# A change to a kernel

A Trainium2 kernel in raw Bass. Each change is traced through the code before it is run; then its result is given, and at the end why.

## The inputs

From the reference program:

~~~python
kernel_name = 'mk_gnn_resnorm_d2_gnn_r32_7c126a'
~~~

The reference program's inputs, by name, type and shape:

~~~text
x: float32 [3125, 128]
src: int32 [53125]
dst: int32 [53125]
edge_type_32: int32 [53125]
edge_weight1: float32 [53125, 1]
L0_gnn_W: float32 [128, 128]
L0_gnn_b: float32 [128]
L0_gnn_gamma: float32 [128]
L0_gnn_beta: float32 [128]
L1_gnn_weight: float32 [8, 128, 128]
L1_gnn_w_comp: float32 [32, 8]
L1_gnn_bias_param: float32 [128]
~~~

## The kernel

This version passes the check below. Parts that the changes do not touch are left out, as marked.

~~~python
from contextlib import ExitStack
import concourse.bass as bass
import numpy as np
from concourse import mybir
F32 = mybir.dt.float32
BF16 = mybir.dt.bfloat16
FP16 = mybir.dt.float16
I32 = mybir.dt.int32
ALU = mybir.AluOpType
ACT = mybir.ActivationFunctionType
AX_X = mybir.AxisListType.X
P = 128
EPS = 1e-5
def gnn_kernel(nc, x, src, dst, etype, eweight, w0, b0, gamma, beta, w1, wcomp, b1, out, xs_dram, x1_dram):
    N, D = x.shape
    E = src.shape[0]
    K = w1.shape[0]
    R = wcomp.shape[0]
    assert D == P
    UNIT = 32
    TILES = -(-E // (UNIT * P)) * UNIT
    HB = -(-N // P)
    NTAIL = N - (HB - 1) * P
    NPAD = HB * P
    WIN = 12
    LAST_BASE = NPAD - WIN
    PASSES = -(-N // WIN) + 1
    KEYS = HB * WIN
    BATCH = 18
    GB = 8
    NB = TILES // (BATCH + GB)
    SPAN = BATCH + GB
    BW = BATCH * WIN
    TG = -(-TILES // P)
    TLAST = TILES - (TG - 1) * P
    FULL_ROWS = E // P - (TG - 1) * P
    REST = E % P
    HALF = 8
    RING = 2 * HALF
    QUAD = 4
    NQ = RING // QUAD
    RINGS = TILES // RING
    PICKS = (HALF - 1, RING - 2)
    STEPS = RINGS + 1
    GROUPS = P // R
    GT = TILES // GROUPS
    CT = 8
    CHUNKS = GT // CT
    CW = CT * GROUPS * K
    TYPE_SLOTS = 3
    EARLY = 7
    X1_PARTS = 3
    QH = -(-HB // 4)
    ADD_STEPS = 13
    assert HB == 4 * (QH - 1) + 1
    assert NQ == 4 and RINGS * RING == TILES and (TILES - RING + PICKS[1] + 1) * P <= E
    assert PICKS[0] // QUAD == 1 and PICKS[1] // QUAD == 3 and len(PICKS) == 2
    assert NB * SPAN == TILES and NB % 2 == 0
    assert GT % CT == 0 and CW <= 512 and TLAST == 32 and 0 < REST
    with ExitStack() as ctx:
        def sb(name, shape, dt):
            return ctx.enter_context(nc.sbuf_tensor(name, shape, dt))
        def ps(name, shape, dt=F32):
            return ctx.enter_context(nc.psum_tensor(name, shape, dt))
        def sem(name):
            return ctx.enter_context(nc.semaphore(name))
# ... lines 67 to 76 left out
        X = sb("X", [P, HB, D], F32)
# ... lines 78 to 106 left out
        OHS = 2 * BATCH
        stage0 = sb("stage0", [P, 2, 2, BATCH], F32)
        sum0 = sb("sum0", [P, NPAD], F32)
        late = sb("late", [P, NPAD + K * RING * WIN], F32)
        sum1 = late[:, 0:NPAD]
        def inside(space, at, dt, *dims):
            words = -(-int(np.prod(dims)) * (4 if dt in (F32, I32) else 2) // 4)
            assert at + words <= space.shape[1]
            names = "abcd"[:len(dims)]
            view = space[:, at:at + words].bitcast(dt).rearrange(
                f"p ({' '.join(names)}) -> p {' '.join(names)}", **dict(zip(names, dims)))
            return view, at + words
        Xparts = sb("Xparts", [P, HB, 3, D], BF16)
        Xp = [Xparts[:, :, i, :] for i in range(3)]
        G0w, at = inside(late, 0, F32, 2 * GB, 3 * D // 2)
        G0, at = inside(late, 0, BF16, 2 * GB, 3, D)
        idx0 = sb("idx0", [P, 2, GB], I32)
        ohw0 = sb("ohw0", [P, 2, GB, WIN], BF16)
        oh_src = sb("oh_src", [P, OHS, P], BF16)
        keys_room = sb("keys_room", [P, OHS * KEYS // 2], F32)
# ... lines 127 to 132 left out
        ITEMS = TG * WIN
        hist_lo = oh_key[:, :, :].rearrange("p s k -> p (s k)")[:, 0:ITEMS * P].rearrange("p (q n) -> p q n", n=P)
        Y_all = sb("Y", [P, HB * D], F32)
        Y = Y_all[:, :].rearrange("p (h f) -> p h f", h=HB)
# ... lines 137 to 140 left out
        is_node, at = inside(sum0, 0, BF16, WIN, TG, P)
        room = sb("room", [P, max((TYPE_SLOTS + 2) * CT * P, BATCH * WIN * HB)], F32)
        types, at = inside(room, 0, I32, TYPE_SLOTS, CT * P)
        oh_type, at = inside(room, at, BF16, 2, CT * P)
        counts, at = inside(room, 0, BF16, 2, HB, BW)
        S, at = inside(room, 0, F32, RING, K, WIN)
# ... lines 147 to 172 left out
        z_ps = [ps(f"z_ps{i}", [P, 512]) for i in range(2)]
        misc = [ps(f"misc{i}", [P, 512]) for i in range(2)]
        coef_ps = [z_ps[0], ring_ps[3]]
        xT_ps = [misc[0], z_ps[1]]
        back_ps = [misc[0], misc[1], z_ps[0], z_ps[1]]
        s_iota = sem("s_iota")
        s_const = sem("s_const")
# ... lines 180 to 188 left out
        s_loop = sem("s_loop")
# ... lines 190 to 206 left out
        s_cnt = sem("s_cnt")
        s_z = sem("s_z")
        s_zadd = sem("s_zadd")
        s_turn = sem("s_turn")
# ... lines 211 to 231 left out
        s_relu = sem("s_relu")
        s_g0 = [sem(f"s_g0_{i}") for i in range(2 * GB)]
        s_stagei = sem("s_stagei")
        s_g0free = sem("s_g0free")
# ... lines 236 to 245 left out
        s_x1d = sem("s_x1d")
        s_ohpick = sem("s_ohpick")
        s_pick = sem("s_pick")
        s_picked = sem("s_picked")
        s_wparts = sem("s_wparts")
        s_merge = sem("s_merge")
        s_bnorm = sem("s_bnorm")
        s_dbcmm = sem("s_dbcmm")
        s_xbeta = sem("s_xbeta")
        s_froot = sem("s_froot")
        s_fshift = sem("s_fshift")
        def passes(eng):
            eng.wait_ge(s_prep, 1)
            return eng.value_load(npass_i[0:1, 0:1], min_val=1, max_val=PASSES)
        halves = (slice(0, (HB + 1) // 2), slice((HB + 1) // 2, HB))
        def four(q):
            hs = slice(4 * q, min(4 * q + 4, HB))
            return hs, slice(hs.start * P, hs.stop * P)
        def block_rows(h):
            return P if h < HB - 1 else NTAIL
        def edges_by_tile(a):
            full = (TG - 1) * P * P
            return (a[0:full].rearrange("(g t p) -> t g p", t=P, p=P),
                    a[full:full + FULL_ROWS * P].rearrange("(t p) -> t p", p=P),
                    a[full + FULL_ROWS * P:E].rearrange("(t p) -> t p", t=1))
        def load_types(eng, c):
            for g in range(GROUPS):
                e0 = (g * GT + c * CT) * P
                n = min(CT * P, E - e0)
                eng.dma_start(types[g * R:(g + 1) * R, c % TYPE_SLOTS, 0:n],
                              etype[e0:e0 + n].partition_broadcast(R)).then_inc(s_types[c % TYPE_SLOTS], 16)
        block = ctx.enter_context(nc.Block())
        @block.sync
        def _(sp):
            def load_edges(tile, a, signal):
                main, rows, rest = edges_by_tile(a)
                sp.dma_start(tile[:, 0:TG - 1, :], main).then_inc(signal, 16)
                sp.dma_start(tile[0:FULL_ROWS, TG - 1, :], rows).then_inc(signal, 16)
                sp.dma_start(tile[FULL_ROWS:FULL_ROWS + 1, TG - 1, 0:REST], rest).then_inc(signal, 16)
            sp.wait_ge(s_pad, 2)
            load_edges(dst_ti, dst, s_ldst)
            load_edges(src_ti, src, s_lsrc)
            load_edges(ew_t, eweight.rearrange("e o -> (e o)"), s_lew)
            for c in range(TYPE_SLOTS, CHUNKS):
                sp.wait_ge(s_oht, c - TYPE_SLOTS + 1)
                load_types(sp, c)
            words = Xparts[:, :, :, :].rearrange("p h i f -> p h (i f)").bitcast(F32)
            sp.wait_ge(s_act, 4)
            sp.wait_ge(s_xs, 5)
            mid = halves[0].stop
            sp.dma_start(xs_dram[0:mid * P, :].rearrange("(h p) f -> p h f", p=P),
                         words[:, 0:mid, :]).then_inc(s_xsst, 16)
            sp.wait_ge(s_xs, 6)
            sp.dma_start(xs_dram[mid * P:(HB - 1) * P, :].rearrange("(h p) f -> p h f", p=P),
                         words[:, mid:HB - 1, :]).then_inc(s_xsst, 16)
            sp.dma_start(xs_dram[(HB - 1) * P:N, :], words[0:NTAIL, HB - 1, :]).then_inc(s_xsst, 16)
            stride = RING * P
            for n, tile in enumerate(PICKS):
                e0 = tile * P
                last = e0 + (RINGS - 1) * stride
                sp.dma_start(picks_i[0:RINGS - 1, n, :], src[e0:last].rearrange("(r x) -> r x", x=stride)[:, 0:P]
                             ).then_inc(s_lpick, 16)
                sp.dma_start(picks_i[RINGS - 1:RINGS, n, :], src[last:last + P].rearrange("(r x) -> r x", r=1)
                             ).then_inc(s_lpick, 16)
                sp.dma_start(picks_i[RINGS:RINGS + 1, n, :], src[e0:e0 + P].rearrange("(r x) -> r x", r=1)
                             ).then_inc(s_lpick, 16)
            for part in range(X1_PARTS):
                h0, h1 = part * (HB - 1) // X1_PARTS, (part + 1) * (HB - 1) // X1_PARTS
                sp.wait_ge(s_x1, h1)
                sp.dma_start(x1_dram[h0 * P:h1 * P, :].rearrange("(h p) f -> p h f", p=P),
                             Xs[:, h0:h1, :]).then_inc(s_x1st, 16)
            sp.wait_ge(s_x1, HB)
            sp.dma_start(x1_dram[(HB - 1) * P:N, :], Xs[0:NTAIL, HB - 1, :]).then_inc(s_x1st, 16)
            for h in range(HB):
                sp.wait_ge(s_outr, h + 1)
                n = block_rows(h)
                sp.dma_start(out[h * P:h * P + n, :], Y[0:n, h, :]).then_inc(s_out, 16)
            sp.wait_ge(s_out, 16 * HB)
        @block.gpsimd
        def _(pool):
            g = nc.gpsimd
            g.memset(wblk[:, :, :], 0.0).then_inc(s_pad, 1)
            g.memset(dst_ti[:, TG - 1, :], -1)
            g.memset(src_ti[:, TG - 1, :], 0)
            g.memset(ew_t[:, TG - 1, :], 0.0).then_inc(s_pad, 1)
            g.memset(types[:, :, :], 0).then_inc(s_pad, 1)
            g.memset(X[:, HB - 1, :], 0.0).then_inc(s_pad, 1)
            g.memset(ones[:, :], 1.0)
            g.memset(zeros[:, :], 0.0)
            g.memset(ident[:, :], 0.0).then_inc(s_iota, 1)
            pool.wait_ge(s_iota, 1)
            g.affine_select(out=ident[:, :], in_=ident[:, :], compare_op=ALU.not_equal, fill=1.0, base=0,
                            pattern=[[-1, P]], channel_multiplier=1)
            g.memset(eps_c[:, :], EPS)
            imprecise = dict(allow_small_or_imprecise_dtypes=True)
            g.iota(iota_row[:, :], [[1, P]], base=0, channel_multiplier=0, **imprecise)
            g.iota(iota_keys[:, :], [[1, KEYS]], base=1, channel_multiplier=0, **imprecise)
            g.iota(node_id[:, :], [[P, HB]], base=0, channel_multiplier=1, **imprecise)
            g.iota(iota_blk[:, :], [[1, HB]], base=0, channel_multiplier=0, **imprecise)
            g.iota(iota_win[:, :], [[1, WIN]], base=0, channel_multiplier=0, **imprecise)
            g.iota(win_ends[:, :], [[WIN, PASSES]], base=WIN, channel_multiplier=0, **imprecise)
            g.iota(part_id[:, :], [[0, 1]], base=0, channel_multiplier=1).then_inc(s_const, 1)
            pool.wait_ge(s_lwc, 16 * GROUPS)
            rest = wblk[:, :, :].rearrange("p g k -> p (g k)")
            for k in range(3):
                g.tensor_copy(wparts[:, k, :], rest).then_inc(s_wparts, 1)
                pool.wait_ge(s_wparts, 2 * k + 1)
                if k < 2:
                    g.tensor_tensor(rest, rest, wparts[:, k, :], ALU.subtract).then_inc(s_wparts, 1)
                    pool.wait_ge(s_wparts, 2 * k + 2)
            pool.wait_ge(s_relid, 1)
            for c in range(CHUNKS):
                pool.wait_ge(s_types[c % TYPE_SLOTS], 16 * GROUPS * (c // TYPE_SLOTS + 1))
                if c >= 2:
                    pool.wait_ge(s_cmm, c - 1)
                g.tensor_scalar(oh_type[:, c % 2, :], types[:, c % TYPE_SLOTS, :], rel_id[:, :], None,
                                ALU.is_equal).then_inc(s_oht, 1)
            n_pass = passes(pool)
            def stage_keys(w, m, b):
                pool.wait_ge(s_oh, (w * NB + m + 1) * BATCH)
                pool.sem_inc(s_turn)
                g.tensor_copy(stage0[:, b, :, :], keylo[:, :, bass.ds(m * SPAN, BATCH)]).then_inc(s_stage0, 1)
            def gather0(w, m, b):
                pool.wait_ge(s_stagei, w * NB + m + 1)
                pool.sem_inc(s_turn)
                for j in range(GB):
                    q = b * GB + j
                    g.indirect_dma_start(G0w[:, q, :], None, xs_dram[:, :],
                                         bass.IndirectOffsetOnAxis(ap=idx0[:, b, j:j + 1], axis=0)
                                         ).then_inc(s_g0[q], 16)
            pool.wait_ge(s_key, 1)
            stage_keys(0, 0, 0)
            stage_keys(0, 1, 1)
            pool.wait_ge(s_xs, 6)
            g.memset(sum0b, 0.0).then_inc(s_zero, 1)
            with pool.Fori(0, n_pass) as w:
                pool.wait_ge(s_xsst, 48)
                pool.sem_inc(s_turn)
                with pool.Fori(0, NB // 2 - 1) as i:
                    for b in range(2):
                        gather0(w, i * 2 + b, b)
                        stage_keys(w, i * 2 + (2 + b), b)
                gather0(w, NB - 2, 0)
                gather0(w, NB - 1, 1)
                pool.wait_ge(s_key, w + 2)
                pool.sem_inc(s_turn)
                stage_keys(w + 1, 0, 0)
                stage_keys(w + 1, 1, 1)
            g.memset(picks[:, :, :, :], 0.0).then_inc(s_picks, 1)
            pool.wait_ge(s_xs, 2)
            pool.wait_ge(s_lw, 16 * 6)
            g.tensor_tensor(X[:, :, :], X[:, :, :], beta_all[:, :].unsqueeze(1).to_broadcast([P, HB, D]),
                            ALU.add).then_inc(s_xbeta, 1)
            pool.wait_ge(s_cev, CHUNKS)
            pool.wait_ge(s_ew, 1)
            g.tensor_tensor(coef[:, :, :], coef[:, :, :], ew[:, :].unsqueeze(2).to_broadcast([P, TILES, K]),
                            ALU.mult).then_inc(s_coef, 1)
            pool.wait_ge(s_x1st, 16 * (X1_PARTS + 1))
            with pool.Fori(0, n_pass) as w:
                with pool.Fori(0, TILES // RING) as i:
                    for b in range(2):
                        pool.wait_ge(s_stage1, w * (TILES // HALF) + i * 2 + b + 1)
                        pool.sem_inc(s_turn)
                        for j in range(HALF):
                            q = b * HALF + j
                            if q in PICKS:
                                continue
                            g.indirect_dma_start(G[:, q, :], None, x1_dram[:, :],
                                                 bass.IndirectOffsetOnAxis(ap=idx[:, b, j:j + 1], axis=0)
                                                 ).then_inc(s_g[q], 16)
        @block.scalar
        def _(act):
            a = nc.scalar
            act.wait_ge(s_pad, 1)
            for g in range(GROUPS):
                act.dma_start(wblk[g * R:(g + 1) * R, g, :], wcomp).then_inc(s_lwc, 16)
            act.wait_ge(s_pad, 3)
            for c in range(TYPE_SLOTS):
                load_types(act, c)
            act.dma_start(X[:, 0:HB - 1, :],
                          x[0:(HB - 1) * P, :].rearrange("(h p) f -> p h f", p=P)).then_inc(s_lx, 16)
            act.dma_start(W0[:, :], w0).then_inc(s_lw, 16)
            act.dma_start(W1[:, :, :], w1.rearrange("k f o -> f k o")).then_inc(s_lw, 16)
            act.dma_start(beta_all[:, :], beta.partition_broadcast(P)).then_inc(s_lw, 16)
            with nc.allow_non_contiguous_dma("three vectors, once"):
                for vec, tile in ((b0, b0_col), (gamma, gamma_col), (b1, b1_col)):
                    act.dma_start(tile[:, :], vec.rearrange("(o u) -> o u", u=1)).then_inc(s_lw, 16)
            act.wait_ge(s_pad, 4)
            act.dma_start(X[0:NTAIL, HB - 1, :], x[(HB - 1) * P:N, :]).then_inc(s_lx, 16)
            def w_out(chunks):
                for c in chunks:
                    act.wait_ge(s_cmm, c + 1)
                    part = slice(c * CT, (c + 1) * CT)
                    a.copy(coef[:, :, :].rearrange("p (g t) k -> p g t k", g=GROUPS)[:, :, part, :],
                           coef_ps[c % 2][:, 0:CW].rearrange("p (t g k) -> p g t k", g=GROUPS, k=K)
                           ).then_inc(s_cev, 1)
            act.wait_ge(s_tr, 3)
            a.copy(relw[:, :], ring_ps[0][:, 0:TILES])
            a.copy(rel[:, :], ring_ps[0][:, 0:TILES]).then_inc(s_edges, 1)
            a.copy(src_i[:, TILES:TILES + RING], ring_ps[1][:, 0:RING]).then_inc(s_edges, 1)
            a.copy(src_i[:, 0:TILES], ring_ps[1][:, 0:TILES]).then_inc(s_edges, 1)
            act.wait_ge(s_tr, 4)
            a.copy(ew[:, :], ring_ps[2][:, 0:TILES]).then_inc(s_ew, 1)
            w_out(range(EARLY))
            n_pass = passes(act)
            act.wait_ge(s_histmm, n_pass * ITEMS + ITEMS)
            a.activation(dinv[:, :], misc[1][:, 0:HB], ACT.Sqrt, bias=ones[:, 0:1]).then_inc(s_deg, 1)
            w_out(range(EARLY, EARLY + 1))
            for part in range(2):
                for half, hs in enumerate(halves):
                    act.wait_ge(s_xs, part * 2 + half + 1)
                    a.copy(Xp[part][:, hs, :], (Xs, Y)[part][:, hs, :]).then_inc(s_act, 1)
                if part == 0:
                    w_out(range(EARLY + 1, CHUNKS - 1))
            for q in range(QH):
                hs, cols = four(q)
                act.wait_ge(s_xT, q + 1)
                a.copy(sum0[:, cols], xT_ps[q % 2][:, 0:cols.stop - cols.start]).then_inc(s_xTc, 1)
            w_out(range(CHUNKS - 1, CHUNKS))
            act.sem_inc(s_cnt, 4)
            def stage_tiles(w, m, b):
                act.wait_ge(s_g0free, w * NB + m + 1)
                at = m * SPAN + BATCH
                a.copy(idx0[:, b, :], src_i[:, bass.ds(at, GB)])
                a.copy(ohw0[:, b, :, :], ohw[:, bass.ds(at, GB), :]).then_inc(s_stagei, 1)
            def counts_out(w, m, b, ahead=False):
                act.wait_ge(s_z, w * NB + m + 1)
                for j in range(BATCH):
                    if ahead and j == GB + 3:
                        stage_tiles(w, m + 1, 1 - b)
                    act.wait_ge(s_cnt_mm, (w * NB + m) * BATCH + (OHS + j + 1))
                    a.copy(counts[:, b, :, j * WIN:(j + 1) * WIN],
                           ring_ps[(b * BATCH + j) % 4][:, 0:KEYS].rearrange("p (h j) -> p h j", j=WIN)
                           ).then_inc(s_cnt, 1)
            with act.Fori(0, n_pass) as w:
                act.wait_ge(s_ohw, w + 1)
                stage_tiles(w, 0, 0)
                stage_tiles(w, 1, 1)
                counts_out(w, 0, 0)
                with act.Fori(0, NB // 2 - 1) as i:
                    counts_out(w, i * 2 + 1, 1, ahead=True)
                    counts_out(w, i * 2 + 2, 0, ahead=True)
                counts_out(w, NB - 1, 1)
            for q in range(QH):
                hs, cols = four(q)
                act.wait_ge(s_dbcmm, q + 1)
                a.copy(Xs_all[:, cols], ring_ps[q % 4][:, 0:cols.stop - cols.start]).then_inc(s_dbc, 1)
            act.wait_ge(s_lw, 16 * 6)
            for q in range(QH):
                hs, cols = four(q)
                act.wait_ge(s_yev, q + 1)
                a.activation(Y_all[:, cols], Y_all[:, cols], ACT.Relu, bias=b0_col[:, :]).then_inc(s_relu, 1)
            act.wait_ge(s_picks, 3)
            a.copy(unit[:, :], ident[:, :])
            a.copy(picks[0:RINGS + 1, :, :, :], picks_hl[:, :, :, :]).then_inc(s_picks, 1)
            act.wait_ge(s_bn, 1)
            a.activation(bn_scale[:, :], bn_mv[:, 1:2], ACT.Sqrt, bias=eps_c[:, :]).then_inc(s_act, 1)
            act.wait_ge(s_bn, 2)
            for q in range(QH):
                hs, cols = four(q)
                a.activation(Y_all[:, cols], Y_all[:, cols], ACT.Identity, bias=bn_shift[:, :],
                             scale=bn_scale[:, :]).then_inc(s_bnorm, 1)
            def normalise(layer, to, made):
                for q in range(QH + 1):
                    if q < QH:
                        hs, cols = four(q)
                        act.wait_ge(s_fev, layer * QH + q + 1)
                        a.activation(rstd[:, hs], mv[:, hs, 1], ACT.Sqrt, bias=eps_c[:, :]).then_inc(s_froot, 1)
                    if q > 0:
                        act.wait_ge(s_fshift, layer * QH + q)
                        for h in range(4 * q - 4, min(4 * q, HB)):
                            a.activation(to[:, h, :], Y[:, h, :], ACT.Identity, bias=shift[:, h:h + 1],
                                         scale=rstd[:, h:h + 1]).then_inc(made, 1)
            normalise(0, Xs, s_x1)
            for b in range(2):
                a.copy(idx[:, b, :], src_i[:, b * HALF:(b + 1) * HALF]).then_inc(s_stage1, 1)
            act.wait_ge(s_x1, HB)
            act.wait_ge(s_xsst, 48)
            for part in range(2):
                for half, hs in enumerate(halves):
                    if part == 1:
                        act.wait_ge(s_x1d, half + 1)
                    a.copy(Xp[part][:, hs, :], (Xs, Y)[part][:, hs, :]).then_inc(s_x1p, 1)
            a.activation(sum1[:, :], Xs_all[:, :], ACT.Identity, bias=b1_col[:, :], scale=0.0).then_inc(s_act, 1)
            def picked_out(w, i, n):
                act.wait_ge(s_pick, (w * RINGS + i) * 2 + (n + 3))
                act.wait_ge(s_mm, w * TILES + i * RING + (PICKS[n] + 1))
                a.copy(G[:, PICKS[n], :], misc[0][:, 0:D]).then_inc(s_picked, 1)
            def sums_out(w, i, ahead=True):
                for q in range(NQ):
                    act.wait_ge(s_mm, w * TILES + i * RING + (RING + (q + 1) * QUAD))
                    if q == 0:
                        act.wait_ge(s_r, w * STEPS + i + 1)
                    a.copy(by_basis[:, :, q * QUAD * WIN:(q + 1) * QUAD * WIN].rearrange("p k (t j) -> p t k j", t=QUAD),
                           ring_ps[q][:, 0:QUAD * K * WIN].rearrange("p (t k j) -> p t k j", t=QUAD, k=K)
                           ).then_inc(s_byb, 1)
                    if q % 2 == 1:
                        t0 = i * RING + (RING + (q // 2) * HALF)
                        a.copy(idx[:, q // 2, :], src_i[:, bass.ds(t0, HALF)]).then_inc(s_stage1, 1)
                        if ahead:
                            picked_out(w, i + 1, q // 2)
            act.sem_inc(s_byb, NQ)
            act.sem_inc(s_picked, 1)
            with act.Fori(0, n_pass) as w:
                picked_out(w, 0, 0)
                picked_out(w, 0, 1)
                with act.Fori(0, RINGS - 1) as i:
                    sums_out(w, i)
                sums_out(w, RINGS - 1, ahead=False)
            normalise(1, Y, s_outr)
        @block.tensor
        def _(pe):
            t = nc.tensor
            pe.wait_ge(s_const, 1)
            pe.wait_ge(s_tab, 1)
            for k, col in ((0, base_t), (1, max_t)):
                for g in range(TG):
                    last = t.matmul(misc[k][0:1, g * P:(g + 1) * P], col[:, g:g + 1], ident[:, :],
                                    start=True, stop=True)
            last.then_inc(s_tr, 1)
            pe.wait_ge(s_lew, 48)
            pe.sem_inc(s_histmm, ITEMS)
            for k, by_tile in enumerate((rel_t, src_t, ew_t)):
                for g in range(TG):
                    n = P if g < TG - 1 else TLAST
                    last = t.transpose(ring_ps[k][:, g * P:g * P + n], by_tile[0:n, g, :], ident[0:n, 0:n])
                last.then_inc(s_tr, 1)
            def w_of_edges(chunks):
                for c in chunks:
                    pe.wait_ge(s_oht, c + 1)
                    if c >= 2:
                        pe.wait_ge(s_cev, c - 1)
                    for j in range(CT):
                        for k in range(3):
                            last = t.matmul(coef_ps[c % 2][:, j * GROUPS * K:(j + 1) * GROUPS * K],
                                            oh_type[:, c % 2, j * P:(j + 1) * P], wparts[:, k, :],
                                            start=(k == 0), stop=(k == 2))
                    last.then_inc(s_cmm, 1)
            pe.wait_ge(s_wparts, 5)
            w_of_edges(range(EARLY))
            n_pass = passes(pe)
            t.matmul(misc[1][:, 0:HB], zeros[:, :], zeros[:, 0:HB], start=True, stop=False,
                     skip_group_check=True)
            with pe.Fori(0, n_pass) as w:
                for q in range(ITEMS):
                    pe.wait_ge(s_hist, w * ITEMS + (q + 1))
                    t.matmul(misc[1][:, 0:HB], hist_lo[:, q, :], hist_blk[:, q, :],
                             start=False, stop=False, skip_group_check=True).then_inc(s_histmm, 1)
            pe.sem_inc(s_cnt_mm, OHS)
            w_of_edges(range(EARLY, CHUNKS - 1))
            pe.wait_ge(s_xs, 2)
            for q in range(-(-HB // 4)):
                if q >= 2:
                    pe.wait_ge(s_xTc, q - 1)
                for j in range(min(4, HB - 4 * q)):
                    last = t.transpose(xT_ps[q % 2][:, j * P:(j + 1) * P], Xs[:, 4 * q + j, :], ident[:, :])
                last.then_inc(s_xT, 1)
            w_of_edges(range(CHUNKS - 1, CHUNKS))
            pe.wait_ge(s_xTc, -(-HB // 4))
            pe.sem_inc(s_z, 2)
            pe.sem_inc(s_g0free, 2)
            pe.sem_inc(s_mm, RING)
            def count(m, b, j):
                if j % 4 == 0:
                    pe.wait_ge(s_oh, m * BATCH + (OHS + min(j + 4, BATCH)))
                if j % 2 == 0:
                    pe.wait_ge(s_cnt, m * BATCH + (j + 2))
                t.matmul(ring_ps[(b * BATCH + j) % 4][:, 0:KEYS], oh_src[:, b * BATCH + j, :],
                         oh_key[:, b * BATCH + j, :], start=True, stop=True).then_inc(s_cnt_mm, 1)
            def aggregate(m, b, j, turn):
                if j == 0:
                    pe.wait_ge(s_cnt, m * BATCH + (4 + BATCH))
                    pe.wait_ge(s_zadd, m * 2 + 2)
                for q in range(j * 3 * HB // BATCH, (j + 1) * 3 * HB // BATCH):
                    last = t.matmul(z_ps[b][:, 0:BW], Xp[q % 3][:, q // 3, :], counts[:, b, q // 3, :],
                                    start=(q == 0), stop=(q == 3 * HB - 1))
                if j == 0:
                    pe.wait_ge(s_stagei, m + 1)
                if j < GB:
                    pe.wait_ge(s_g0[b * GB + j], turn * 16 + 16)
                    for k in range(3):
                        gathered = t.matmul(misc[b][:, j * WIN:(j + 1) * WIN], G0[:, b * GB + j, k, :],
                                            ohw0[:, b, j, :], start=(k == 0), stop=(k == 2))
                if j == GB - 1:
                    gathered.then_inc(s_g0free, 1)
                if j == BATCH - 1:
                    last.then_inc(s_z, 1)
            def step(m, b, turn):
                count(m + 1, 1 - b, 0)
                count(m + 1, 1 - b, 1)
                for j in range(BATCH):
                    aggregate(m, b, j, turn)
                    if j + 2 < BATCH:
                        count(m + 1, 1 - b, j + 2)
            pe.wait_ge(s_cev, CHUNKS)
            pe.wait_ge(s_ew, 1)
            pe.wait_ge(s_act, 4)
            pe.wait_ge(s_xs, 6)
            with pe.Fori(0, n_pass) as w:
                for j in range(BATCH):
                    count(w * NB, 0, j)
                with pe.Fori(0, NB // 2 - 1) as i:
                    step(w * NB + i * 2, 0, w * (NB // 2) + i)
                    step(w * NB + i * 2 + 1, 1, w * (NB // 2) + i)
                turn = w * (NB // 2) + (NB // 2 - 1)
                step(w * NB + NB - 2, 0, turn)
                for j in range(BATCH):
                    aggregate(w * NB + NB - 1, 1, j, turn)
            pe.wait_ge(s_cnt, n_pass * (NB * BATCH) + 4)
            for q in range(QH):
                hs, cols = four(q)
                if q >= 4:
                    pe.wait_ge(s_dbc, q - 3)
                for j in range(hs.stop - hs.start):
                    last = t.matmul(ring_ps[q % 4][:, j * P:(j + 1) * P],
                                    dinv[:, hs.start + j:hs.start + j + 1].to_broadcast([P, P]), ident[:, :],
                                    start=True, stop=True)
                last.then_inc(s_dbcmm, 1)
            pe.wait_ge(s_lw, 16 * 6)
            pe.wait_ge(s_dbc, QH)
            for q in range(QH):
                hs, cols = four(q)
                pe.wait_ge(s_merge, q + 1)
                if q >= 4:
                    pe.wait_ge(s_yev, q - 3)
                t.matmul(ring_ps[q % 4][:, 0:cols.stop - cols.start], W0[:, :], sum0[:, cols],
                         start=True, stop=True).then_inc(s_y, 1)
            def back(layer, by_feature, ready):
                for q in range(QH):
                    hs, cols = four(q)
                    n = layer * QH + q
                    if ready:
                        pe.wait_ge(ready, q + 1)
                    if n >= 4:
                        pe.wait_ge(s_radd, n - 3)
                    for j in range(hs.stop - hs.start):
                        at = cols.start + j * P
                        last = t.transpose(back_ps[n % 4][:, j * P:(j + 1) * P], by_feature[:, at:at + P], ident[:, :])
                    last.then_inc(s_back, 1)
            back(0, Y_all, s_bnorm)
            pe.sem_inc(s_r, 1)
            def sources(i, oh_done):
                pe.wait_ge(s_ohpick, oh_done)
                for part in range(2):
                    last = t.matmul(misc[1][:, 0:2 * P], unit[:, bass.ds(i, 1)].to_broadcast([P, P]),
                                    picks[:, part, :, :].rearrange("p n e -> p (n e)"),
                                    start=(part == 0), stop=(part == 1))
                last.then_inc(s_srcs, 1)
            def pick(w, i, n, part):
                if part == 0:
                    pe.wait_ge(s_ohpick, (w * RINGS + i) * 2 + (n + 3))
                    pe.wait_ge(s_picked, (w * RINGS + i) * 2 + (n + 1))
                half = 3 * HB // 2
                for c in range(half) if part == 0 else range(half, 3 * HB):
                    last = t.matmul(misc[0][:, 0:D], oh_pick[:, n, c // 3, :], Xp[c % 3][:, c // 3, :],
                                    start=(c == 0), stop=(c == 3 * HB - 1))
                if part == 1:
                    last.then_inc(s_pick, 1)
            def tiles_of(w, i, quads, beside=False):
                for q in quads:
                    if q % 2 == 0:
                        pe.wait_ge(s_S, (w * RINGS + i) * 2 + (q // 2 + 1))
                    pe.wait_ge(s_byb, (w * RINGS + i) * NQ + (q + 1))
                    for j in range(q * QUAD, (q + 1) * QUAD):
                        if j in PICKS:
                            pe.wait_ge(s_picked, (w * RINGS + i) * 2 + (PICKS.index(j) + 2))
                        else:
                            pe.wait_ge(s_g[j], (w * RINGS + i) * 16 + 16)
                        at = (j - q * QUAD) * K * WIN
                        t.matmul(ring_ps[q][:, at:at + K * WIN], G[:, j, :],
                                 S[:, j, :, :].rearrange("p k j -> p (k j)"),
                                 start=True, stop=True).then_inc(s_mm, 1)
                    if beside:
                        if q == 2:
                            sources(i + 2, (w * RINGS + i) * 2 + 6)
                        pick(w, i + 1, q // 2, q % 2)
            def through_bases(w, i, step, quads, bank):
                pe.wait_ge(s_byb, (w * RINGS + i) * NQ + (NQ + quads.stop))
                pe.wait_ge(s_add, w * STEPS + step + 1)
                cols = slice(quads.start * QUAD * WIN, quads.stop * QUAD * WIN)
                for k in range(K):
                    last = t.matmul(z_ps[bank][:, cols], W1[:, k, :], by_basis[:, k, cols],
                                    start=(k == 0), stop=(k == K - 1))
                last.then_inc(s_r, 1)
            pe.sem_inc(s_pick, 2)
            pe.wait_ge(s_picks, 4)
            pe.wait_ge(s_radd, QH)
            sources(0, 2)
            pe.wait_ge(s_x1p, 4)
            pe.wait_ge(s_x1d, 4)
            whole, first, second = range(NQ), range(NQ // 2), range(NQ // 2, NQ)
            with pe.Fori(0, n_pass) as w:
                for n in range(2):
                    if n == 1:
                        sources(1, w * RINGS * 2 + 4)
                    for part in range(2):
                        pick(w, 0, n, part)
                with pe.Fori(0, RINGS - 1) as i:
                    tiles_of(w, i, whole, beside=True)
                    through_bases(w, i, i, whole, 0)
                tiles_of(w, RINGS - 1, first)
                through_bases(w, RINGS - 1, RINGS - 1, first, 0)
                tiles_of(w, RINGS - 1, second)
                through_bases(w, RINGS - 1, RINGS - 1, second, 1)
            pe.wait_ge(s_ohpick, n_pass * (RINGS * 2) + 4)
            pe.wait_ge(s_add, n_pass * STEPS + 1)
            back(1, sum1, None)
        @block.vector
        def _(dve):
            v = nc.vector
            class Chain:
                def __init__(self, counter):
                    self.counter, self.n = counter, 0
                def restart(self):
                    dve.sem_inc(s_turn)
                    dve.sem_clear(self.counter)
                    self.n = 0
                def done(self, ins):
                    self.n += 1
                    ins.then_inc(self.counter, 1)
                    dve.wait_ge(self.counter, self.n)
            done = Chain(s_dve).done
            loop = Chain(s_loop)
            dve.wait_ge(s_const, 1)
            done(v.tensor_scalar(part_id[:, :], part_id[:, :], R - 1, None, ALU.bitwise_and))
            v.tensor_copy(rel_id[:, :], part_id[:, :]).then_inc(s_relid, 1)
            dve.wait_ge(s_ldst, 48)
# ... lines 773 to 783 left out
            dve.wait_ge(s_tr, 1)
            v.tensor_copy(base_i[:, :], misc[0][0:1, :])
            v.tensor_copy(base_row0[:, :], misc[0][0:1, :])
            done(v.tensor_copy(base_row[:, :], misc[0][0:1, :]))
            done(v.tensor_tensor(span_row[:, :], misc[1][0:1, :], base_row[:, :], ALU.subtract))
            done(v.tensor_reduce(span_max[:, :], span_row[:, :], AX_X, ALU.max))
            done(v.tensor_scalar(win_ends[:, :], win_ends[:, :], span_max[:, :], None, ALU.is_le))
# ... lines 791 to 827 left out
            def next_windows():
                v.tensor_scalar(relw[:, :], relw[:, :], float(-WIN), None, ALU.add)
                loop.done(v.tensor_scalar(base_row[:, :], base_row[:, :], float(WIN), float(LAST_BASE),
                                          ALU.add, ALU.min))
            def next_starts():
                loop.done(v.tensor_copy(base_i[:, :], base_row[:, :]))
            def pair_starts():
                two = base_row[:, :].rearrange("p (k u) -> p k u", u=2)
                return v.scalar_tensor_tensor(base_two[:, :].unsqueeze(2), two[:, :, 1:2], 4096.0, two[:, :, 0:1],
                                              ALU.mult, ALU.add)
            def two_batches(i, b0=0, n=2):
                first = (i * 2 + b0) * SPAN
                loaded = nc.values_load_multi_w_load_instructions(
                    base_two[0:1, bass.ds(i * SPAN + b0 * SPAN // 2, n * SPAN // 2)],
                    engines=[mybir.EngineType.DVE], min_val=0, max_val=LAST_BASE * 4097,
                    skip_runtime_bounds_check_because="two starts, each clamped to 0..LAST_BASE when made")[1]
                def start(b, tile):
                    at = (b - b0) * SPAN + tile
                    value = loaded[at // 2]
                    value = (value >> 12) if at % 2 else (value & 4095)
                    return value.with_bounds(min_val=0, max_val=LAST_BASE)
                return start
            def starts(tile, n):
                return nc.values_load_multi_w_load_instructions(
                    base_i[0:1, bass.ds(tile, n)], engines=[mybir.EngineType.DVE], min_val=0, max_val=LAST_BASE,
                    skip_runtime_bounds_check_because="clamped to 0..LAST_BASE when made")[1]
            def one_hots(m, b, beside=None):
                dve.wait_ge(s_stage0, m + 1)
                dve.wait_ge(s_cnt_mm, (m + 1) * BATCH)
                for j in range(BATCH):
                    q = b * BATCH + j
                    v.tensor_scalar(oh_src[:, q, :], iota_row[:, :], stage0[:, b, 1, j:j + 1], None, ALU.is_equal)
                    v.tensor_scalar(oh_key[:, q, :], iota_keys[:, :], stage0[:, b, 0, j:j + 1], None,
                                    ALU.is_equal).then_inc(s_oh, 1)
                    if beside and j < ADD_STEPS:
                        for k in range(j * SPAN // ADD_STEPS, (j + 1) * SPAN // ADD_STEPS):
                            beside(k)
            def add_batch(w, i, b, start):
# ... lines 866 to 868 left out
                dve.sem_clear(s_loop2)
                dve.wait_ge(s_z, m + 3)
                chains = [(sum0[:, :], s_loop), (sum0b, s_loop2)]
                per_chain = SPAN // 2
                def add(n):
                    total, counter = chains[n % 2]
                    bank, j = (z_ps, n) if n < BATCH else (misc, n - BATCH)
                    at = start(b, n)
                    ins = v.tensor_tensor(total[:, bass.ds(at, WIN)], total[:, bass.ds(at, WIN)],
                                          bank[b][:, j * WIN:(j + 1) * WIN],
                                          ALU.add).then_inc(counter if n // 2 + 1 < per_chain else s_zadd, 1)
                    if n >= 2:
                        ins._wait_ge(counter, n // 2)
                return add
            def window_one_hots(tiles):
                n = tiles.stop - tiles.start
                some = [P, NB, n, WIN]
                v.tensor_tensor(ohw[:, :, :].rearrange("p (m t) j -> p m t j", m=NB)[:, :, tiles, :],
                                relw[:, :].rearrange("p (m t) -> p m t", m=NB)[:, :, tiles]
                                .unsqueeze(3).to_broadcast(some),
                                iota_win[:, :].unsqueeze(1).unsqueeze(1).to_broadcast(some),
                                ALU.is_equal).then_inc(s_ohw, 1)
            def make_keys():
                loop.restart()
                loop.done(v.tensor_scalar(valid[:, :], relw[:, :], 0.0, None, ALU.is_ge))
                v.scalar_tensor_tensor(keylo[:, 0, :], src_hi[:, :], float(WIN), relw[:, :], ALU.mult, ALU.add)
                loop.done(v.scalar_tensor_tensor(valid[:, :], relw[:, :], float(WIN - 1), valid[:, :], ALU.is_le,
                                                 ALU.mult))
                v.scalar_tensor_tensor(keylo[:, 0, :], keylo[:, 0, :], 1.0, valid[:, :], ALU.add,
                                       ALU.mult).then_inc(s_key, 1)
                window_one_hots(slice(BATCH, SPAN))
            pair_starts()
            dve.wait_ge(s_deg, 1)
# ... lines 902 to 916 left out
            for half, hs in enumerate(halves):
                dve.wait_ge(s_act, 2 + half + 1)
                v.tensor_tensor(Xp[2][:, hs, :], Y[:, hs, :], Xp[1][:, hs, :], ALU.subtract).then_inc(s_xs, 1)
            dve.sem_inc(s_zadd, 4)
            dve.sem_inc(s_oh, OHS)
            with dve.Fori(0, n_pass) as w:
                one_hots(w * NB, 0)
# ... lines 924 to 926 left out
                dve.wait_ge(s_xTc, QH)
                dve.sem_inc(s_turn)
                with dve.Fori(0, (NB - 4) // 2) as i:
                    start = two_batches(i)
# ... lines 931 to 1008 left out
            def one_hot_of_sources(w, i, n):
                dve.wait_ge(s_pick, (w * RINGS + i) * 2 + (n + 1))
                dve.wait_ge(s_srcs, w * RINGS + i + 1)
                v.tensor_tensor(oh_pick[:, n, :, :],
                                misc[1][:, n * P:(n + 1) * P].unsqueeze(1).to_broadcast([P, HB, P]),
                                node_id[:, :].unsqueeze(2).to_broadcast([P, HB, P]),
                                ALU.is_equal).then_inc(s_ohpick, 1)
            dve.wait_ge(s_y, QH)
            dve.sem_inc(s_ohpick, 2)
            for n in range(2):
                one_hot_of_sources(0, 0, n)
            v.tensor_copy(relw[:, :], rel[:, :])
            v.tensor_copy(base_row[:, :], base_row0[:, :])
            done(v.tensor_copy(base_i[:, :], base_row0[:, :]))
            dve.sem_inc(s_add, 1)
            dve.wait_ge(s_x1, HB)
            for half, hs in enumerate(halves):
# ... lines 1026 to 1030 left out
            def coefficients(w, i, b):
                t0 = i * RING + b * HALF
                dve.wait_ge(s_mm, w * TILES + t0 + HALF)
                v.tensor_tensor(
                    S[:, b * HALF:(b + 1) * HALF, :, :],
                    ohw[:, bass.ds(t0, HALF), :].unsqueeze(2).to_broadcast([P, HALF, K, WIN]),
                    coef[:, bass.ds(t0, HALF), :].unsqueeze(3).to_broadcast([P, HALF, K, WIN]),
                    ALU.mult).then_inc(s_S, 1)
# ... lines 1039 to 1053 left out
            with dve.Fori(0, n_pass) as w:
                window_one_hots(slice(0, SPAN))
                dve.wait_ge(s_ohw, n_pass + w + 2)
                dve.sem_inc(s_turn)
                for b in range(2):
                    coefficients(w, 0, b)
# ... lines 1060 to 1082 left out
_INS = ['x', 'src', 'dst', 'edge_type_32', 'edge_weight1', 'L0_gnn_W', 'L0_gnn_b', 'L0_gnn_gamma',
        'L0_gnn_beta', 'L1_gnn_weight', 'L1_gnn_w_comp', 'L1_gnn_bias_param']
_OUTS = [((3125, 128), 'float32')]
def kernel(**inputs):
# ... lines 1087 to 1092 left out
    for name in _INS:
        a = _np.ascontiguousarray(inputs[name])
        arrays[f"in_{name}_dram"] = a
        args.append(nc.dram_tensor(f"in_{name}_dram", a.shape, _mybir.dt.from_np(a.dtype), kind="ExternalInput").ap())
    for i, (shape, dtype) in enumerate(_OUTS):
        dt = _mybir.dt.from_np(_np.dtype(dtype))
        args.append(nc.dram_tensor(f"out_{i}_dram", shape, dt, kind="ExternalOutput").ap())
    args.append(nc.dram_tensor("xs_dram", (3125, 192), _mybir.dt.float32, kind="Internal").ap())
    args.append(nc.dram_tensor("x1_dram", _OUTS[0][0], _mybir.dt.float32, kind="Internal").ap())
# ... lines 1102 to 1106 left out
~~~

## The check

Each version is built for the chip and then run in the instruction-level simulator with its race detector on. The run must end, and the outputs must be finite and agree with the reference within bounds. A version can fail by a data race, a semaphore race, a deadlock, NaN or inf, wrong values, a read of memory that it has not written, or a refusal by the build. The simulator fills memory that was never written with NaN and refuses most reads of bytes that still belong to an earlier tile. The race detector takes semaphore waits and drains, with what follows from them, as order. Queue order serves between TensorE's matmuls and transposes, except in the row-tile case below; on another engine it does not order a compute instruction's write after an earlier compute instruction's read, whatever the distance. It also counts as data races, when nothing orders them, two engines on one PSUM bank and 32-partition quadrant, reads included; two matmuls from different row tiles of one tiling mode into one bank and quadrant; and two Pool instructions in which different Q7 cores both read or both write the same 16 partitions, the cores being counted from each operand's start partition. A wait on an engine's compute instruction covers its earlier compute instructions. Most reads of SBUF or PSUM bytes last written under another tensor's name are refused, padding included.

## Change 1, to the kernel above

~~~diff
--- before.py
+++ after.py
@@ -383,8 +383,8 @@
                 pool.sem_inc(s_turn)
                 with pool.Fori(0, NB // 2 - 1) as i:
                     for b in range(2):
+                        stage_keys(w, i * 2 + (2 + b), b)
                         gather0(w, i * 2 + b, b)
-                        stage_keys(w, i * 2 + (2 + b), b)
                 gather0(w, NB - 2, 0)
                 gather0(w, NB - 1, 1)
                 pool.wait_ge(s_key, w + 2)
@@ -471,12 +471,12 @@
             def counts_out(w, m, b, ahead=False):
                 act.wait_ge(s_z, w * NB + m + 1)
                 for j in range(BATCH):
-                    if ahead and j == GB + 3:
-                        stage_tiles(w, m + 1, 1 - b)
                     act.wait_ge(s_cnt_mm, (w * NB + m) * BATCH + (OHS + j + 1))
                     a.copy(counts[:, b, :, j * WIN:(j + 1) * WIN],
                            ring_ps[(b * BATCH + j) % 4][:, 0:KEYS].rearrange("p (h j) -> p h j", j=WIN)
                            ).then_inc(s_cnt, 1)
+                if ahead:
+                    stage_tiles(w, m + 1, 1 - b)
             with act.Fori(0, n_pass) as w:
                 act.wait_ge(s_ohw, w + 1)
                 stage_tiles(w, 0, 0)
@@ -619,17 +619,17 @@
                 for q in range(j * 3 * HB // BATCH, (j + 1) * 3 * HB // BATCH):
                     last = t.matmul(z_ps[b][:, 0:BW], Xp[q % 3][:, q // 3, :], counts[:, b, q // 3, :],
                                     start=(q == 0), stop=(q == 3 * HB - 1))
-                if j == 0:
+                n = j - (BATCH - GB)
+                if n == 0:
                     pe.wait_ge(s_stagei, m + 1)
-                if j < GB:
-                    pe.wait_ge(s_g0[b * GB + j], turn * 16 + 16)
+                if n >= 0:
+                    pe.wait_ge(s_g0[b * GB + n], turn * 16 + 16)
                     for k in range(3):
-                        gathered = t.matmul(misc[b][:, j * WIN:(j + 1) * WIN], G0[:, b * GB + j, k, :],
-                                            ohw0[:, b, j, :], start=(k == 0), stop=(k == 2))
-                if j == GB - 1:
+                        gathered = t.matmul(misc[b][:, n * WIN:(n + 1) * WIN], G0[:, b * GB + n, k, :],
+                                            ohw0[:, b, n, :], start=(k == 0), stop=(k == 2))
+                if n == GB - 1:
                     gathered.then_inc(s_g0free, 1)
-                if j == BATCH - 1:
-                    last.then_inc(s_z, 1)
+                    pe.sem_inc(s_z, 1)
             def step(m, b, turn):
                 count(m + 1, 1 - b, 0)
                 count(m + 1, 1 - b, 1)
~~~

### Trace

1. Hunks in order.
 - Hunk 1 (Pool): in the `NB // 2 - 1` loop, `stage_keys(w, m + 2, b)` now precedes `gather0(w, m, b)`. It touches stage0, idx0, G0, s_oh, s_stage0, s_stagei, s_g0.
 - Hunk 2 (ACT): in `counts_out`, `stage_tiles(w, m + 1, 1 - b)` moves from before j == 11 to after all 18 evacuations. It touches idx0, ohw0, s_g0free, s_stagei.
 - Hunk 3 (PE): gathered matmuls move from j = 0..7 to j = 10..17, with n = j - 10. They touch misc[b], G0, ohw0. The increment `last.then_inc(s_z, 1)` is replaced by `pe.sem_inc(s_z, 1)` after the gathered matmul that increments s_g0free.

2. Hunk 1: can Pool now block on something that needs its own gather? `stage_keys` waits `s_oh >= (w * NB + m' + 1) * BATCH` with m' = m + 2, and s_oh is seeded with OHS = 36. For m = 0 that is 54, so 18 one-hots, batch 0. `one_hots(w * NB, 0)` stands before the inner DVE loop and waits s_stage0 >= 1 (staged before the loop) and s_cnt_mm >= 18 (seed 36). It does not need z of batch 0. For a middle m = 4 the wait is 126, minus 36 is 90, so batches 0..4. One_hots(4) needs s_cnt_mm >= 90, so 54 counts, batches 0..2. PE needs one_hots(m + 1) to finish step m, through `pe.wait_ge(s_oh, m * BATCH + (OHS + ...))` inside `count(m + 1, ...)`. So one_hots(4) must already come before z(4) in the DVE order, and gather(4) behind it closes no cycle. The exact interleaving inside `add_batch` is left out. The last trip stages batch NB - 1, waiting on one_hots(NB - 3), and the two tail gathers follow. No cycle shows.

3. Is stage0 overwritten early? Slot b is rewritten for m + 2 only after s_oh shows one_hots(m) complete. The wait is unchanged by the move. It closes there.

4. Hunk 2: does the later staging deadlock with PE? stage_tiles(m + 1) waits `s_g0free >= w * NB + m + 2`. With seed 2 that means m aggregates, batches 0..m-1. The caller, `counts_out(m)`, waits `s_z >= m + 1`, so batches 0..m-2. For m = 1: stage_tiles(2) needs g0free 3, so aggregate(0) complete.
 Aggregate(0) needs s_stagei >= 1 (have 2), s_g0 gathers (Pool), and at j == 0 `s_cnt >= 22`, so 18 evacuations by counts_out(0). Its interleaved count(1, j) up to j = 17 wait s_cnt >= 18 + 18 = 36, so 32 evacuations, which counts_out(1) supplies for count(1, 0..13). All 18 are done before stage_tiles(2), and none needs stage_tiles(2). Then aggregate(0) finishes, stage_tiles(2) passes, and stagei is 3.

5. A middle trip, m = 5: aggregate(6) wants stagei >= 7, so stage_tiles(6), which follows counts_out(5). It waits aggregate(4), already earlier in PE order. counts_out(6) comes after stage_tiles(6) and waits s_z >= 7, which is aggregate(4) too. The delay adds no new requirement. The final ahead call is counts_out(NB - 2), staging NB - 1; `counts_out(w, NB - 1, 1)` stages none. Counts of s_stagei are as before.

6. Are idx0 and ohw0 safe? Rewriting slot 1 - b with tiles of m + 1 waits on g0free for batch m - 1. That increment is on the n == 7 gathered matmul, after all waits on s_g0 of that batch and all reads of G0 and ohw0. A wait on a PE matmul covers PE's earlier ones. Pool then overwrites G0 after s_stagei. Closed.

7. Hunk 3, indices: BATCH - GB = 10, so j = 10 gives n = 0 and j = 17 gives n = 7. Columns are n * 12 .. 95 of misc[b], with slots b * 8 + n. All eight are produced. `turn * 16 + 16` is unchanged. misc[b] is overwritten at j >= 10, after the j == 0 wait `s_zadd >= m * 2 + 2`, so the DVE adds of m - 2 are complete. Legal and covered.

8. Is z_ps complete before its reader starts? At j = 17 the order issued is: last z matmuls (q up to 3 * HB - 1), three gathered matmuls into misc[b] columns 84..95 (the third carries s_g0free), then `pe.sem_inc(s_z, 1)`. The Trainium skill's PSUM page states that a semaphore increment on a sequencer-only instruction can fire once prior instructions are dispatched, while the matmul is still in flight; the increment has to sit on the producing instruction or on a drain. No drain stands between. So s_z no longer means completion of either matmul group.

9. Who consumes s_z? First ACT: counts_out(m) writes counts[:, b], which aggregate(m - 2) read. Is this a race? ACT also waits `s_cnt_mm >= (w*NB+m)*BATCH + (OHS + j + 1)`, so count(m, j) is complete. Count(m, 0) is issued in step m - 1, after all of aggregate(m - 2) on PE, and carries its own `then_inc(s_cnt_mm, 1)`. That completion covers the older matmuls. This side closes.

10. Second, DVE: `dve.wait_ge(s_z, m + 3)` and then `v.tensor_tensor(total..., bank[b][:, j * WIN:...])` with bank z_ps or misc. For the first batch the wait is 3: seed 2 plus the sem_inc of aggregate(0). Is another completion known to DVE? In `one_hots(m')`, `dve.wait_ge(s_cnt_mm, (m' + 1) * BATCH)` means counts through batch m' - 2. With m' = 2 that is count(0); with m' = 3, count(1). The last count of step 0 is count(1, 17), issued in the j == 15 trip, before aggregate j = 16 and 17. So the z matmuls of j = 16, 17 and gathered n = 6, 7 come after anything s_cnt_mm covers. Count(2), which would cover them, needs `one_hots(4)` at DVE, later than the adds of batch 0. s_g0free carries completion, but only ACT waits on it in the printed lines, and s_stagei goes to Pool and PE.

11. Could the left-out lines of `add_batch` close this? The printed wait right before the chains is s_z, and the three unseen lines stand ahead of it; they are not guessed at. With the printed lines, PE's write into z_ps[0] (last q values, stop matmul) and misc[0] has no ordering with the DVE read of the same bank and all quadrants. The same holds for each middle batch and for batch NB - 1, whose aggregate has no later count beside it at all.

12. Weighing: hunks 1 and 2 and the index shift hold. The weak point is `pe.sem_inc(s_z, 1)`. It is a plain single-source increment, so the semaphore itself is not ambiguous; the memory behind it is unordered. Values may well come out right, but the detector should report the DVE read of z_ps/misc against the in-flight matmuls, at the first batch of the first pass. The forecast is a data race; the remaining chance is that the increment is treated as ordered behind the matmuls.

Verdict before the run: it fails with a data race (chance of passing: 12 in 100).

### Result

The version failed with a data race.

~~~text
PsumBankConflict: PSUM bank conflict (core 0): DVE READ(z_ps0) and the earlier PE WRITE(z_ps0) both use PSUM bank 4, partitions 0-31, and nothing orders them: the earlier instruction is PE instruction #538 and engine DVE is only synchronized with PE instructions through #526.
Prior Instruction I-2183 :  PE Matmult out=[dt.float32@z_ps0_set:[[512, 128], [1, 216]]] in=[dt.bfloat16@room_set+5184:[[10800, 128], [1, 216]], dt.bfloat16@Xparts_set+9472:[[9600, 128], [1, 128]]] start_tensor_calc=False stop_tensor_calc=True tile_size=(128, 128) tile_position=(0, 0) 
Current Instruction I-3767 : DVE TensorTensor out=[dt.float32@sum0_set:R[DVE_tmp_3772][[3200, 128], [1, 12]]] in=[dt.float32@sum0_set:R[DVE_tmp_3772][[3200, 128], [1, 12]], dt.float32@z_ps0_set:[[512, 128], [1, 12]]] op=AluOpType.add  update:S[s_loop]++1
~~~

## Trying a fix

Step 8 found it, and step 10 its reader. PE #538 is the stopping `Matmult` into `z_ps0`; DVE is synchronized only through #526 when its `TensorTensor` reads bank 4. A matmul issued after both groups must carry `s_z`; running each trip's gathered part first makes `last` that matmul.

~~~diff
--- before.py
+++ after.py
@@ -617,7 +617,4 @@
                     pe.wait_ge(s_cnt, m * BATCH + (4 + BATCH))
                     pe.wait_ge(s_zadd, m * 2 + 2)
-                for q in range(j * 3 * HB // BATCH, (j + 1) * 3 * HB // BATCH):
-                    last = t.matmul(z_ps[b][:, 0:BW], Xp[q % 3][:, q // 3, :], counts[:, b, q // 3, :],
-                                    start=(q == 0), stop=(q == 3 * HB - 1))
                 n = j - (BATCH - GB)
                 if n == 0:
@@ -630,5 +627,9 @@
                 if n == GB - 1:
                     gathered.then_inc(s_g0free, 1)
-                    pe.sem_inc(s_z, 1)
+                for q in range(j * 3 * HB // BATCH, (j + 1) * 3 * HB // BATCH):
+                    last = t.matmul(z_ps[b][:, 0:BW], Xp[q % 3][:, q // 3, :], counts[:, b, q // 3, :],
+                                    start=(q == 0), stop=(q == 3 * HB - 1))
+                if j == BATCH - 1:
+                    last.then_inc(s_z, 1)
             def step(m, b, turn):
                 count(m + 1, 1 - b, 0)
~~~

At j = 17 the gathered n = 7 matmuls precede q = 70..74, so the completion of `last` covers `misc[b]` and `z_ps[b]`. `s_z` still gains one per batch, and `s_g0free` keeps its own matmul. Waiting for `s_stagei` before the j = 10 z matmuls closes no cycle. The remaining risk is a left-out guard before DVE rewrites `ohw`, since change 1 makes the last `stage_tiles` read later; the printed order makes that unlikely to fail. Chance of passing: 82 in 100.

The patched version passed the check.

The run confirms that the completion of `last` orders both banks for DVE in the simulator; the patched version was not run on a chip. The patch cures the fault. It keeps hunks 1 and 2 and hunk 3's move of the gathered matmuls to j = 10..17, and takes back only that hunk's `pe.sem_inc(s_z, 1)`. From j = 10 on, z matmuls now stand behind that trip's gather wait. An increment on a drain would also serve. "the printed order makes that unlikely to fail" is a guess: the calls of `make_keys` are left out.

## Why change 1 failed

The Trainium skill's PSUM page settles the rule: an increment carried by a sequencer instruction can fire once earlier instructions are dispatched, so it does not mark their completion. Before the change, gathers at j = 0..7 and `last.then_inc(s_z, 1)` at j = 17 gave the protection.

A chip would be exposed too: the page calls this pattern unsafe and describes a same-bank overlap as a collision error with wrong reads (not run).

The trace in hindsight. The trace's forecast was right. Steps 8 and 10 decided it. One false statement, in step 10: "Count(2), which would cover them, needs `one_hots(4)` at DVE". Count(2, 0) waits `s_oh` >= 36 + 36 + 4 = 76, which is 40 real one-hots, so four of batch 2; it is `one_hots(4)` that waits for count(2), by `s_cnt_mm` >= 90. The conclusion survives, since in the printed lines DVE learns of count(2) in `one_hots(4)`. Step 11 left the unseen lines of `add_batch` open; the message shows they do not close the gap. The pass of the patched version, which keeps hunks 1 and 2, supports steps 2 to 6 in the simulator, though no run tested either hunk alone.

To carry over. When a completion increment moves from an engine instruction, such as a matmul, to a sequencer instruction, such as `pe.sem_inc`, with no covering wait or drain of that engine before it, treat it as a dispatch signal only. When other matmuls are moved beside it, check that the increment sits on a matmul that is, or is issued after, the last write that the waiter reads, or on a drain behind those writes.
